# A change to a kernel

A Trainium2 kernel in raw Bass. Each change is traced through the code before it is run; then its result is given, and at the end why.

## The inputs

From the reference program:

~~~python
kernel_name = 'mk_gnn_preln_d2_gnn_r16_19786e'
_drawn_inputs = setup_inputs
def setup_inputs(seed: int=0):
    np.random.seed(seed)
    _w = jnp.asarray
    def _rec_inputs():
        import jax
        import jax.numpy as jnp
        _gk = jax.random.key(seed)
        x = -0.0001978 + 0.9998 * jax.random.normal(jax.random.fold_in(_gk, 1), (6250, 128), jnp.float32)
        _s = jax.random.randint(jax.random.fold_in(_gk, 2), (100000,), 0, 6250, jnp.int32)
        _d = jax.random.randint(jax.random.fold_in(_gk, 3), (100000,), 0, 6250, jnp.int32)
        _loop = jnp.arange(6250, dtype=jnp.int32)
        src = jnp.concatenate([_s, _d, _loop])
        dst = jnp.concatenate([_d, _s, _loop])
        _o = jnp.argsort(dst, stable=True)
        src = src[_o]
        dst = dst[_o]
        return (x, src, dst)
    x, src, dst = _rec_inputs()
    def _L0_gnn_setup():
        import jax, jax.numpy as jnp
        import numpy as np
        N_NODES = 3125
        N_EDGES = 50000
        D_MODEL = 128
        N_HEAD = 8
        key = jax.random.key(seed)
        k_e, k_x, k_q, k_k, k_v = jax.random.split(key, 5)
        bound = float(np.sqrt(6.0 / (D_MODEL + D_MODEL)))
        return {'edge_index': jax.random.randint(k_e, (2, N_EDGES), 0, N_NODES, dtype=jnp.int64), 'embeds': jax.random.normal(k_x, (N_NODES, D_MODEL), dtype=jnp.float32), 'Wq': jax.random.uniform(k_q, (D_MODEL, D_MODEL), jnp.float32, -bound, bound), 'Wk': jax.random.uniform(k_k, (D_MODEL, D_MODEL), jnp.float32, -bound, bound), 'Wv': jax.random.uniform(k_v, (D_MODEL, D_MODEL), jnp.float32, -bound, bound), 'gamma': jnp.ones((D_MODEL,), jnp.float32), 'beta': jnp.zeros((D_MODEL,), jnp.float32), 'n_head': N_HEAD}
    _L0_gnn_all = _L0_gnn_setup()
    _L0_gnn_in = {k: v for k, v in _L0_gnn_all.items() if k in ('Wq', 'Wk', 'Wv', 'gamma', 'beta')}
    del _L0_gnn_all
    def _L1_gnn_setup():
        import jax, jax.numpy as jnp
        import numpy as np
        N_NODES = 2500
        N_EDGES = 40000
        D_FEAT = 128
        key = jax.random.key(seed)
        k1, k2, k3, k4 = jax.random.split(key, 4)
        x = jax.random.normal(k1, (N_NODES, D_FEAT), dtype=jnp.float32)
        beta = jax.random.uniform(k2, (1,), dtype=jnp.float32)
        row = jax.random.randint(k3, (N_EDGES,), 0, N_NODES)
        col = (row + 1 + jax.random.randint(k4, (N_EDGES,), 0, N_NODES - 1)) % N_NODES
        edge_index = jnp.stack([row, col]).astype(jnp.int64)
        return {'x': x, 'beta': beta, 'edge_index': edge_index}
    _L1_gnn_all = _L1_gnn_setup()
    _L1_gnn_in = {k: v for k, v in _L1_gnn_all.items() if k in ('beta',)}
    del _L1_gnn_all
    return {'x': x, 'src': src, 'dst': dst, 'L0_gnn_Wq': _L0_gnn_in['Wq'], 'L0_gnn_Wk': _L0_gnn_in['Wk'], 'L0_gnn_Wv': _L0_gnn_in['Wv'], 'L0_gnn_gamma': _L0_gnn_in['gamma'], 'L0_gnn_beta': _L0_gnn_in['beta'], 'L1_gnn_beta': _L1_gnn_in['beta']}
def setup_inputs(seed=0):
    import zlib
    import numpy as np
    out = dict(_drawn_inputs(seed))
    spreads = {'L0_gnn_gamma': (1.0, 0.2), 'L0_gnn_beta': (0.0, 0.1)}
    factors = {}
    for name, (base, spread) in spreads.items():
        noise = np.random.default_rng([zlib.crc32(name.encode()), seed]).standard_normal(out[name].shape)
        drawn = base * np.exp(spread * noise) if base else spread * noise
        out[name] = jnp.asarray(drawn.astype(out[name].dtype))
    for name, factor in factors.items():
        out[name] = (out[name] * factor).astype(out[name].dtype)
    return out
~~~

## The kernel

This version passes the check below. Parts that the changes do not touch are left out, as marked.

~~~python
import concourse.bass as bass
from concourse import mybir
from contextlib import ExitStack
P = 128
N = 6250
D = 128
HEADS = 8
HD = D // HEADS
E = 206250
NBLK = (N + P - 1) // P
NPAD = NBLK * P
NBUK = NBLK + 1
TAIL = N - (NBLK - 1) * P
LASTB = NBLK - 1
STEP = 10
CHUNK = 90
SPC = CHUNK // STEP
SIGN_AT, STAGE_AT, ROWS_AT, ADDR_AT, HOT_AT, ROWI_AT = 1, 3, 5, 7, 3, 8
WHOLE_AT = (1,)
MULTIPLIED = CHUNK // STEP - len(WHOLE_AT)
TURN_AT, PROJECT_AT, MEANS_AT, SQUARES_AT = (0, 4), (2, 6), (5, 6, 7), 9
LEAD, PEEL = 2, 2
QT = 2
CSTORE = 3
NCHUNK = 18
COLS = NCHUNK * CHUNK
LASTROW = E - (P - 1) * COLS
PAD_SRC = P * NBLK
BATCH = 10
BATCHES = CHUNK // BATCH
BRING = 3
GT = 4
GE = GT * P
ROW = GT
CG = (P * CHUNK + NBUK * (ROW - 1) + ROW * P - 1) // (ROW * P)
ALL_ROWS = (E + NCHUNK * NBLK * (ROW - 1)) // ROW
GROUPS = (ALL_ROWS + NBLK * (P - 1)) // P
ROOM = GROUPS + NCHUNK * CG
NT = GT * GROUPS
PACK = 256
# ... lines 41 to 47 stand in the diff
f32 = mybir.dt.float32
bf16 = mybir.dt.bfloat16
i32 = mybir.dt.int32
ALU = mybir.AluOpType
ACT = mybir.ActivationFunctionType
AX_X = mybir.AxisListType.X
ds = bass.ds
def need(eng, semaphore, value):
    if isinstance(value, int) and value <= 0:
        return
    eng.wait_ge(semaphore, value)
class Chain:
    def __init__(self, eng, semaphore):
        self.eng, self.semaphore, self.count = eng, semaphore, 0
    def __call__(self, instruction):
        self.count += 1
        instruction.then_inc(self.semaphore, 1)
        self.eng.wait_ge(self.semaphore, self.count)
def over(ap, n):
    return ap.unsqueeze(2).broadcast_to((ap.shape[0], ap.shape[1], n))
def under(ap, n):
    return ap.unsqueeze(1).broadcast_to((ap.shape[0], n, ap.shape[1]))
def sort_and_project(nc, mem, dram, ins):
    src, dst, x, wq, wk, wv, gamma, beta, cos_beta = ins
    with ExitStack() as ctx:
        def sb(name, shape, dt=f32):
            return ctx.enter_context(nc.sbuf_tensor(name, shape, dt))
        def sem(name):
            return ctx.enter_context(nc.semaphore(name))
        iota, ident, x_sb, q_sb = mem["iota"], mem["ident"], mem["x"], mem["q"]
        h_sb = mem["h"][:, 0:NBLK * D].rearrange("p (t f) -> p t f", f=D)
        slots, loc_f, blkid, gb_sb, cb_sb = mem["slots"], mem["loc"], mem["blkid"], mem["gb"], mem["cb"]
        PS = mem["psum"]
# ... lines 81 to 96 left out
        row_no = mem["slot_words"][:, 0:CG * P].bitcast(f32)
        hot_words = mem["acc"][:, 0:3 * NBUK * CHUNK // 2].bitcast(bf16)
        hot = hot_words[:, 0:2 * NBUK * CHUNK].rearrange("p (r b c) -> p r b c", r=2, c=CHUNK)
        bucket_no = hot_words[:, 2 * NBUK * CHUNK:3 * NBUK * CHUNK].rearrange("p (b c) -> p b c", c=CHUNK)
        start = sb("start", [P, CG * P], bf16)
        iota_g = start[:, 0:2 * GROUPS].bitcast(f32)
        ge = start[:, 2 * GROUPS:3 * GROUPS]
# ... lines 104 to 127 left out
        rows = sb("rows", [NBUK, NCHUNK])
        before = sb("before", [NBUK, NCHUNK])
        first = sb("first", [NBUK, NCHUNK])
# ... lines 131 to 158 left out
        s_hot = sem("s_hot")
# ... lines 160 to 178 left out
        s_row = [sem("s_row0"), sem("s_row1")]
# ... lines 180 to 210 left out
        block = ctx.enter_context(nc.Block())
# ... lines 212 to 236 left out
        def _(sp):
# ... lines 238 to 251 left out
            sp.dma_start(cnt[:, :].rearrange("b (k j) -> b k j", j=STEP),
                         dram["counts"].rearrange("k (b j) -> b k j", j=STEP)).then_inc(s_cntb, 16)
# ... lines 254 to 258 left out
            for r in range(2):
                sp.dma_start(offrow[:, r:r + 1, :], dram["offs"][:, r:r + 1, :]).then_inc(s_row[r], 16)
            def stores(t, r):
                for half in range(2):
                    tiles = tiles_of(t, r, half)
                    if tiles:
                        s, first_tile, n = tiles
                        sp.wait_ge(s_hnow, s + 1)
                        sp.dma_start(h_sb[:, ds(first_tile, n), :], h_now[:, half, 0:n, :]).then_inc(s_hd[half], 16)
# ... lines 268 to 274 left out
            def loads(t, r):
                if not (isinstance(t, int) and t == NCHUNK // 2 - 1):
                    sp.wait_ge(s_rank, SPC * (2 * t + r) + 1)
                    sp.dma_start(offrow[:, r:r + 1, :], dram["offs"][:, ds(2 * t + r + 2, 1), :]).then_inc(s_row[r], 16)
# ... lines 279 to 288 left out
        def _(pool):
# ... lines 290 to 292 left out
            nc.gpsimd.memset(ident[:, :], 0.0).then_inc(s_pool, 1)
# ... lines 294 to 336 left out
        def _(pe):
# ... lines 338 to 340 left out
            for ch in range(NCHUNK):
                pe.wait_ge(s_hot, ch + 1)
                need(pe, s_cntrow, ch - 3)
                for m in range(SPC):
                    last = nc.tensor.matmul(cnt_ps[ch % 4], ones_b[:, :], hot[:, ch % 2, :, m * STEP:(m + 1) * STEP],
                                            start=(m == 0), stop=(m == SPC - 1))
                last.then_inc(s_cnt, 1)
            pe.wait_ge(s_gcount, 2)
            nc.tensor.matmul(base_ps, tri[0:NBUK, 0:NBUK], bk[:, 1:2], start=True, stop=True)
            nc.tensor.matmul(first_ps, tri[0:NBUK, 0:NBUK], rows[:, :], start=True, stop=True).then_inc(s_base, 1)
# ... lines 351 to 355 left out
            def rank(t, r, m):
                ch = 2 * t + r
                need(pe, s_ranked, SPC * ch + m)
                if m == 0:
                    pe.wait_ge(s_hot, NCHUNK + ch + 1)
                    pe.wait_ge(s_row[r], 16 * t + 16)
# ... lines 362 to 367 left out
            def rows_of(t, r):
# ... lines 369 to 372 left out
                for g in range(CG):
                    last = nc.tensor.matmul(row_ps[:, 3 * g:3 * g + 3], start[0:NBUK, g * P:(g + 1) * P],
                                            step_b[:, ds(ch, 1), :].rearrange("p o k -> p (o k)"),
                                            start=True, stop=True)
                last.then_inc(s_rows, 1)
            def project(tiles, half, turn):
                s, first_tile, n = tiles
                if turn:
                    pe.wait_ge(s_hnow, s + 1)
                    need(pe, s_hTc, s)
                    for k in range(n):
                        last = nc.tensor.transpose(hT_ps[:, k * P:(k + 1) * P], h_now[:, half, k, :], ident[:, :])
                    last.then_inc(s_hT, 1)
                else:
# ... lines 387 to 390 left out
                    for k in range(n):
                        last = nc.tensor.matmul(qkv_ps[k], hT[:, k * P:(k + 1) * P], w_sb[:, :], start=True, stop=True)
                    last.then_inc(s_qkv, 1)
            def chunk(t, r):
                ch, following, next_but_one = 2 * t + r, after(t, r, 1), after(t, r, 2)
                need(pe, s_stage, ch - 1)
                for b in range(BATCHES):
# ... lines 398 to 411 left out
                    for c in range(BATCH):
                        last = nc.tensor.matmul(place_ps[r], to_part[:, k, c, :], to_place[:, k, c, :],
# ... lines 414 to 426 left out
        def _(act):
# ... lines 428 to 431 left out
            def squares(a, b):
                act.wait_ge(s_mean, len(MEANS_AT))
                for t in range(a, min(b, NBLK)):
                    nc.scalar.activation(q_sb[:, t, :], x_sb[:, t, :], ACT.Square, bias=stat[:, 0, t:t + 1],
                                         accum_out=stat[:, 1, t:t + 1]).then_inc(s_sq, 1)
# ... lines 437 to 460 left out
            def chunk(t, r):
                ch, following = 2 * t + r, after(t, r, 1)
                act.wait_ge(s_pknow, ch + 1)
                for b in range(BATCHES):
                    k, q = b % BRING, BATCHES * ch + b
                    for half in range(2):
                        tiles = tiles_of(t, r, half)
                        if tiles and b == TURN_AT[half]:
# ... lines 469 to 471 left out
                            for tile in range(n):
                                last = nc.scalar.activation(
# ... lines 474 to 477 left out
                    if b not in WHOLE_AT:
                        act.wait_ge(s_equal, q + 1)
                        for c in range(BATCH):
                            last = nc.scalar.activation(to_place[:, k, c, :], is_place[:, k, :, c], ACT.Copy,
# ... lines 482 to 509 left out
        def _(dve):
# ... lines 511 to 604 left out
            def total(t, r, m):
                k, q = (SPC * r + m) % 2, SPC * (2 * t + r) + m
                dve.wait_ge(s_ranked, q + 1)
                nc.vector.reduce_sum(pos_f[:, m * STEP:(m + 1) * STEP],
                                     ranked[:, k, :].rearrange("p (c b) -> p c b", c=STEP),
                                     AX_X).then_inc(s_pos, 1)
            def row_numbers(t, r):
                dve.wait_ge(s_rows, 2 * t + r + 1)
                nc.vector.reduce_sum(row_f[:, :], row_ps.rearrange("p (g k) -> p g k", k=3), AX_X).then_inc(s_rowsread, 1)
            def split(t, r):
# ... lines 615 to 624 left out
                tt(place_b[:, r, :], pos_g[:, :], pos_s[:, :], ALU.add).then_inc(s_split, 1)
            def addresses(t, r):
                ch = 2 * t + r
                dve.wait_ge(s_rowsread, ch + 1)
                stt(row_i[:, 0, :], row_f[:, :], 0.5, rho[:, :], ALU.mult, ALU.add).then_inc(s_rowi, 1)
# ... lines 630 to 634 left out
                stt(addr[:, r, :], row_i[:, 1, :], float(ROOM), row_i[:, 2, :],
                    ALU.mult, ALU.add).then_inc(s_addr, 1)
            def chunk(t, r):
                ch, following, next_but_one = 2 * t + r, after(t, r, 1), after(t, r, 2)
                dve.wait_ge(s_split, 5 * ch + 5)
                for b in range(BATCHES):
                    k, q, col = b % BRING, BATCHES * ch + b, BATCH * b
                    dve.wait_ge(s_used, q + 1)
                    tt(is_place[:, k, :, :], under(place_b[:, r, col:col + BATCH], CG * ROW),
                       place_no[:, :, :], ALU.is_equal).then_inc(s_equal, 1)
                    if following:
                        pick(*following, b)
                    if b in WHOLE_AT:
                        dve.wait_ge(s_equal, q + 1)
                        dve.wait_ge(s_pknow, ch + 1)
                        tt(to_place[:, k, :, :].rearrange("p c n -> p n c"), is_place[:, k, :, :],
                           under(pk_now[:, r, col:col + BATCH], CG * ROW), ALU.mult).then_inc(s_whole, 1)
                    tt(to_part[:, k, :, :], over(pos_r[:, r, col:col + BATCH], P),
                       under(iota[:, :], BATCH), ALU.is_equal).then_inc(s_topart, 1)
# ... lines 654 to 679 left out
            nc.vector.tensor_copy(blkid[:, :], gid[:, :]).then_inc(s_gidread, 1)
# ... lines 681 to 688 left out
def walk(eng, step, ring, first=-2, drain=4, peel=1):
    whole = (GROUPS - ring) // ring
    for i in range(first, peel * ring):
        step(i, i % ring, i // ring)
    with eng.Fori(peel, whole) as t:
        for u in range(ring):
            step(ring * t + u, u, t)
    for i in range(ring * whole, GROUPS + drain):
        step(i, i % ring, i // ring)
def inside(g):
    return not isinstance(g, int) or 0 <= g < GROUPS
def block_of(eng, blkid, g):
    return eng.value_load(blkid[0:1, ds(g, 1)], min_val=0, max_val=LASTB)
def gather_groups(pool, ring, table, G, idx, s_idx, s_read, s_gat, s_go):
    def step(i, u, t):
# ... lines 704 to 712 left out
    walk(pool, step, ring, first=0, drain=0)
def rows_of_groups(sp, ring, row_loc, s_read, s_row, dram):
    def step(i, u, t):
        if inside(i):
            need(sp, s_read, i - ring + 1)
            sp.dma_start(row_loc[:, u % ring, :], dram["loc_rows"][ds(i, 1), :].broadcast_to((P, GE))).then_inc(s_row[u % ring], 16)
    walk(sp, step, ring, first=0, drain=0)
def layer0_edges(nc, mem, dram):
    with ExitStack() as ctx:
        def sb(name, shape, dt=f32):
            return ctx.enter_context(nc.sbuf_tensor(name, shape, dt))
        def sem(name):
            return ctx.enter_context(nc.semaphore(name))
        iota, ident, q_sb = mem["iota"], mem["ident"], mem["q"]
        slots, loc_f, blkid, acc = mem["slots"], mem["loc"], mem["blkid"], mem["acc"]
        acc = acc[:, 0:NBLK * AW0]
        part_no = mem["part_no"]
        PS = mem["psum"]
        G = sb("kv_rows", [P, RING0, GT, 2 * D])
        idx = sb("idx_ring", [P, RING0, GT], i32)
        hot = sb("hot0", [P, NEAR, GE])
        hotT = sb("hotT0", [P, NEAR, GE])
        row_loc = sb("row_loc0", [P, NEAR, GE], bf16)
        by_tile = sb("by_tile", [P, SLABS, P], bf16)
        prod = sb("prod0", [P, GE])
# ... lines 738 to 740 left out
        Q_ps = [PS[:, 512 * k:512 * k + GE] for k in range(NEAR)]
        S_ps = [PS[:, 512 * k:512 * k + AW0] for k in range(NEAR, 2 * NEAR)]
# ... lines 743 to 751 left out
        s_row = [sem(f"s_row0_{k}") for k in range(NEAR)]
        s_hot = sem("s_hot0")
        s_hotT = sem("s_hotT0")
        s_q = sem("s_q0")
        s_prod = sem("s_prod0")
# ... lines 757 to 760 left out
        s_sum = sem("s_sum0")
        s_acc = sem("s_acc0")
        block = ctx.enter_context(nc.Block())
# ... lines 764 to 767 left out
        def _(sp):
            sp.wait_ge(s_bytile, 1)
            sp.dma_start(loc_tiles[0:whole * P, :].rearrange("(k t) e -> t k e", t=P), by_tile[:, 0:whole, :]).then_inc(s_stored, 16)
            sp.wait_ge(s_bytile, 2)
            sp.dma_start(loc_tiles[whole * P:NT, :], by_tile[0:rest, whole, :]).then_inc(s_stored, 16)
            sp.wait_ge(s_stored, 32)
            rows_of_groups(sp, NEAR, row_loc, s_hotT, s_row, dram)
        @block.gpsimd
        def _(pool):
            nc.gpsimd.iota(part_no[:, :], [[0, 1]], base=0, channel_multiplier=1,
                           allow_small_or_imprecise_dtypes=True).then_inc(s_part, 1)
            gather_groups(pool, RING0, dram["kv"], G, idx, s_idx, s_vx, s_gat, s_go)
        @block.scalar
        def _(act):
            def indices(g, u):
                if inside(g):
                    nc.scalar.copy(idx[:, u, :], slots[:, ds(GT * g, GT)]).then_inc(s_idx, 1)
            for g in range(RING0):
                indices(g, g)
            act.wait_ge(s_turned, 1)
            nc.scalar.activation(by_tile[:, 0:whole, :], tile_ps[:, 0:whole, :], ACT.Copy).then_inc(s_bytile, 1)
            nc.scalar.activation(by_tile[0:rest, whole, :], tile_ps[0:rest, whole, :], ACT.Copy).then_inc(s_bytile, 1)
            def step(i, u, t):
                if inside(i):
                    v = u % NEAR
                    act.wait_ge(s_clip, i + 1)
                    need(act, s_sum, i + 1 - NEAR)
                    nc.scalar.activation(vx[:, v, :, D:AW0], clip[:, v, :].rearrange("p (j h) -> p j h", h=HEADS),
                                         ACT.Exp).then_inc(s_ex, 1)
                    indices(i + RING0, u)
            walk(act, step, RING0, first=0, drain=0)
        @block.tensor
        def _(pe):
            for k in range(SLABS):
                w = min(P, NT - k * P)
                last = nc.tensor.transpose(tile_ps[0:w, k, :], loc_f[:, k * P:k * P + w], ident[:, :])
            last.then_inc(s_turned, 1)
            pe.wait_ge(s_bytile, 2)
            def step(i, u, t):
                if inside(i + 3):
                    k = (u + 3) % NEAR
                    blk = block_of(pe, blkid, i + 3)
                    pe.wait_ge(s_hotT, i + 4)
                    need(pe, s_prod, i + 4 - NEAR)
                    for j in range(GT):
                        last = nc.tensor.matmul(Q_ps[k][:, j * P:(j + 1) * P], hotT[:, k, j * P:(j + 1) * P],
                                                q_sb[:, ds(blk, 1), :].rearrange("p o f -> p (o f)"),
                                                start=True, stop=True)
                    last.then_inc(s_q, 1)
                if inside(i - 3):
                    k = (u - 3) % NEAR
                    pe.wait_ge(s_vx, i - 2)
                    pe.wait_ge(s_hot, i - 2)
                    need(pe, s_acc, i - 2 - NEAR)
                    for j in range(GT):
                        last = nc.tensor.matmul(S_ps[k], hot[:, k, j * P:(j + 1) * P],
                                                vx[:, k, j, :], start=(j == 0), stop=(j == GT - 1))
                    last.then_inc(s_sum, 1)
            walk(pe, step, RING0, first=-3, drain=3)
        @block.vector
        def _(dve):
            nc.vector.memset(acc[:, :], 0.0).then_inc(s_zero, 1)
            dve.wait_ge(s_zero, 1)
            dve.wait_ge(s_part, 1)
            def step(i, u, t):
                if inside(i + 4):
                    k = u % NEAR
                    turn = (RING0 // NEAR) * t + u // NEAR + 1
                    dve.wait_ge(s_row[k], 16 * (turn + 1))
                    need(dve, s_q, i + 5 - NEAR)
                    nc.vector.tensor_scalar(hotT[:, k, :], row_loc[:, k, :], part_no[:, 0:1], None,
                                            ALU.is_equal).then_inc(s_hotT, 1)
                if inside(i):
                    dve.wait_ge(s_gat[u], 16 * GT * (t + 1))
                    dve.wait_ge(s_q, i + 1)
                    need(dve, s_red, i)
                    nc.vector.tensor_tensor(prod[:, :].rearrange("p (j f) -> p j f", f=D),
                                            Q_ps[u % NEAR].rearrange("p (j f) -> p j f", f=D),
                                            G[:, u, :, 0:D], ALU.mult).then_inc(s_prod, 1)
                if inside(i - 2):
# ... lines 848 to 851 left out
                    nc.vector.tensor_tensor(v[:, :, 0:D].rearrange("p j (h d) -> p j h d", d=HD),
                                            G[:, (u - 2) % RING0, :, D:2 * D].rearrange("p j (h d) -> p j h d", d=HD),
                                            v[:, :, D:AW0].unsqueeze(3).broadcast_to((P, GT, HEADS, HD)),
                                            ALU.mult).then_inc(s_vx, 1)
                if inside(i):
                    dve.wait_ge(s_prod, i + 1)
                    need(dve, s_clip, i + 1 - NEAR)
                    nc.vector.reduce_sum(att[:, u % NEAR, :],
                                         prod[:, :].rearrange("p (a d) -> p a d", d=HD), AX_X).then_inc(s_red, 1)
                if inside(i - 2):
                    nc.vector.tensor_tensor(hot[:, k, :].rearrange("p (j n) -> p j n", n=P),
                                            over(loc_f[:, ds(GT * (i - 2), GT)], P), under(iota[:, :], GT),
                                            ALU.is_equal).then_inc(s_hot, 1)
# ... lines 865 to 869 left out
                if inside(i - 5):
                    blk = block_of(dve, blkid, i - 5)
                    dve.wait_ge(s_sum, i - 4)
                    need(dve, s_acc, i - 5)
                    rows = acc[:, ds(blk * AW0, AW0)]
                    nc.vector.tensor_tensor(rows, rows, S_ps[(u - 5) % NEAR], ALU.add).then_inc(s_acc, 1)
            walk(dve, step, RING0, first=-4, drain=5)
def between_layers(nc, mem, dram):
    with ExitStack() as ctx:
        def sb(name, shape, dt=f32):
            return ctx.enter_context(nc.sbuf_tensor(name, shape, dt))
        def sem(name):
            return ctx.enter_context(nc.semaphore(name))
        x_sb, q_sb, gb, cb = mem["x"], mem["q"], mem["gb"], mem["cb"]
        h_sb = mem["h"][:, 0:NBLK * D].rearrange("p (t f) -> p t f", f=D)
        acc = mem["acc"][:, 0:NBLK * AW0].rearrange("p (t f) -> p t f", f=AW0)
        table = mem["acc"][:, 0:NBLK * TW].rearrange("p (t f) -> p t f", f=TW)
        sums = mem["h"][:, :].rearrange("p (t f) -> p t f", f=AW1)
# ... lines 888 to 899 left out
        block = ctx.enter_context(nc.Block())
        @block.sync
        def _(sp):
            sp.wait_ge(s_tab, 1)
            sp.dma_start(dram["h1"].rearrange("(t p) f -> p t f", p=P), table[:, :, :]).then_inc(s_h1, 16)
            sp.wait_ge(s_h1, 16)
        @block.scalar
        def _(act):
            for n, (centred, square) in enumerate(((q_sb, h_sb), (h_sb, q_sb), (table[:, :, 0:D], q_sb))):
                act.wait_ge(s_centred, n + 1)
                nc.scalar.activation(square[:, :, :], centred[:, :, :], ACT.Square).then_inc(s_sq, 1)
                act.wait_ge(s_var, n + 1)
                nc.scalar.activation(std[:, :], var[:, :], ACT.Sqrt).then_inc(s_std, 1)
        @block.vector
        def _(dve):
            link = Chain(dve, s_v)
            tt, ts = nc.vector.tensor_tensor, nc.vector.tensor_scalar
            def normalise(src, centred, squares, n, eps):
                link(nc.vector.reduce_sum(mean[:, :], src, AX_X))
                link(ts(mean[:, :], mean[:, :], 1.0 / D, None, ALU.mult))
                tt(centred[:, :, :], src, over(mean[:, :], D), ALU.subtract).then_inc(s_centred, 1)
                dve.wait_ge(s_sq, n)
                link(nc.vector.reduce_sum(var[:, :], squares[:, :, :], AX_X))
                ts(var[:, :], var[:, :], 1.0 / D, eps, ALU.mult, ALU.add).then_inc(s_var, 1)
                dve.wait_ge(s_std, n)
                link(nc.vector.reciprocal(rstd[:, :], std[:, :]))
            link(ts(rden[:, :, :], acc[:, :, D:AW0], 1e-8, None, ALU.add))
            link(nc.vector.reciprocal(rden[:, :, :], rden[:, :, :]))
            heads = "p t (h d) -> p t h d"
            link(tt(q_sb[:, :, :].rearrange(heads, d=HD), acc[:, :, 0:D].rearrange(heads, d=HD),
                    rden[:, :, :].unsqueeze(3).broadcast_to((P, NBLK, HEADS, HD)), ALU.mult))
            link(tt(q_sb[:, :, :], q_sb[:, :, :], h_sb[:, :, :], ALU.add))
            normalise(q_sb[:, :, :], q_sb, h_sb, 1, 1e-6)
            link(tt(q_sb[:, :, :], q_sb[:, :, :], over(rstd[:, :], D), ALU.mult))
            link(tt(q_sb[:, :, :], q_sb[:, :, :], under(gb[:, 0, :], NBLK), ALU.mult))
            link(tt(q_sb[:, :, :], q_sb[:, :, :], under(gb[:, 1, :], NBLK), ALU.add))
            link(tt(x_sb[:, :, :], x_sb[:, :, :], q_sb[:, :, :], ALU.add))
            normalise(x_sb[:, :, :], h_sb, q_sb, 2, 1e-5)
            link(tt(h_sb[:, :, :], h_sb[:, :, :], over(rstd[:, :], D), ALU.mult))
            nc.vector.memset(table[:, :, D:D + 1], 1.0)
            ts(table[:, :, 0:D], h_sb[:, :, :], 0.0, None, ALU.max).then_inc(s_centred, 1)
            dve.wait_ge(s_sq, 3)
            nc.vector.reduce_sum(var[:, :], q_sb[:, :, :], AX_X).then_inc(s_var, 1)
            dve.wait_ge(s_std, 3)
            link(ts(std[:, :], std[:, :], 1e-30, None, ALU.max))
            link(nc.vector.reciprocal(rstd[:, :], std[:, :]))
            nc.vector.tensor_copy(table[:, :, D + 1:TW], rstd[:, :].unsqueeze(2)).then_inc(s_tab, 1)
            link(ts(mean[:, :], rstd[:, :], cb[:, 0:1], None, ALU.mult))
            link(tt(q_sb[:, :, :], table[:, :, 0:D], over(mean[:, :], D), ALU.mult))
            link(ts(cb[:, 1:2], cb[:, 0:1], -1.0, None, ALU.mult))
            link(tt(cb[:, 2:3], cb[:, 0:1], cb[:, 1:2], ALU.max))
            link(ts(cb[:, 1:2], cb[:, 2:3], 1.01, 1e-3, ALU.mult, ALU.add))
            link(nc.vector.tensor_copy(sums[:, :, :], table[:, :, 0:AW1]))
            link(tt(var[:, :], var[:, :], rstd[:, :], ALU.mult))
            link(tt(var[:, :], var[:, :], mean[:, :], ALU.mult))
            link(ts(mem["top"][:, :], var[:, :], cb[:, 1:2], None, ALU.add))
def layer1_edges(nc, mem, dram):
    with ExitStack() as ctx:
        def sb(name, shape, dt=f32):
            return ctx.enter_context(nc.sbuf_tensor(name, shape, dt))
        def sem(name):
# ... lines 961 to 999 stand in the diff
        s_logit = sem("s_logit")
        s_hotl = sem("s_hotl")
        s_L = sem("s_L")
        s_gmax = sem("s_gmax")
        s_newtop = sem("s_newtop")
        s_fall = sem("s_fall")
        s_top = sem("s_top")
        s_corr = sem("s_corr")
        s_E = sem("s_E")
        s_below = sem("s_below")
        s_wgt = sem("s_wgt")
        s_hotw = sem("s_hotw")
# ... lines 1012 to 1017 stand in the diff
        @block.scalar
        def _(act):
            def indices(g, u):
                if inside(g):
                    nc.scalar.copy(idx[:, u, :], slots[:, ds(GT * g, GT)]).then_inc(s_idx, 1)
            for g in range(RING1):
                indices(g, g)
            def scaled(out, u, scale):
                for j in range(GT):
                    last = nc.scalar.activation(out[:, j * P:(j + 1) * P], hot[:, u, :, j],
# ... lines 1028 to 1164 stand in the diff
        s_v = ctx.enter_context(nc.semaphore("s_v2"))
        s_res = ctx.enter_context(nc.semaphore("s_res"))
        s_out = ctx.enter_context(nc.semaphore("s_out"))
        x_sb, q_sb = mem["x"], mem["q"]
        acc = mem["h"][:, :].rearrange("p (t f) -> p t f", f=AW1)
        half = LASTB // 2
        block = ctx.enter_context(nc.Block())
        @block.vector
        def _(dve):
            link = Chain(dve, s_v)
            sums = acc[:, :, D:AW1].rearrange("p t o -> p (t o)")
            link(nc.vector.reciprocal(den[:, :], sums))
            for a, b in ((0, half), (half, NBLK)):
                link(nc.vector.tensor_tensor(q_sb[:, a:b, :], acc[:, a:b, 0:D], over(den[:, a:b], D), ALU.mult))
                nc.vector.tensor_tensor(q_sb[:, a:b, :], q_sb[:, a:b, :], x_sb[:, a:b, :], ALU.add).then_inc(s_res, 1)
        @block.sync
        def _(sp):
            sp.wait_ge(s_res, 1)
            sp.dma_start(out[0:half * P, :].rearrange("(t p) f -> p t f", p=P), q_sb[:, 0:half, :]).then_inc(s_out, 16)
            sp.wait_ge(s_res, 2)
            sp.dma_start(out[half * P:LASTB * P, :].rearrange("(t p) f -> p t f", p=P),
                         q_sb[:, half:LASTB, :]).then_inc(s_out, 16)
            sp.dma_start(out[LASTB * P:N, :], q_sb[0:TAIL, LASTB, :]).then_inc(s_out, 16)
            sp.wait_ge(s_out, 48)
_INS = ["x", "src", "dst", "L0_gnn_Wq", "L0_gnn_Wk", "L0_gnn_Wv", "L0_gnn_gamma", "L0_gnn_beta", "L1_gnn_beta"]
def program(nc, x, src, dst, wq, wk, wv, gamma, beta, cos_beta, out):
    dram = {
# ... lines 1192 to 1194 left out
        "loc_rows": nc.dram_tensor("loc_rows", (GROUPS, GE), bf16).ap(),
# ... lines 1196 to 1198 left out
    with ExitStack() as ctx:
        def sb(name, shape, dt=f32):
            return ctx.enter_context(nc.sbuf_tensor(name, shape, dt))
        mem = {
            "iota": sb("iota", [P, P]),
            "part_no": sb("part_no", [P, 1]),
            "ident": sb("ident", [P, P]),
            "x": sb("x_sb", [P, NBLK, D]),
            "h": sb("h_sb", [P, NBLK * AW1]),
            "q": sb("q_sb", [P, NBLK, D]),
            "slot_words": sb("slot_words", [P, 2 * NT], i32),
            "blkid": sb("blkid", [1, GROUPS], i32),
            "acc": sb("acc", [P, max(NBLK * AW0, 3 * CHUNK * NBUK // 2)]),
# ... lines 1212 to 1214 left out
            "psum": ctx.enter_context(nc.psum_tensor("psum", [P, 4096], f32)),
        }
        mem["slots"] = mem["slot_words"][:, 0:NT]
        mem["loc"] = mem["slot_words"][:, NT:2 * NT].bitcast(f32)
        sort_and_project(nc, mem, dram, (src, dst, x, wq, wk, wv, gamma, beta, cos_beta))
        layer0_edges(nc, mem, dram)
        between_layers(nc, mem, dram)
        layer1_edges(nc, mem, dram)
        finish(nc, mem, out)
# ... lines 1224 to 1236 left out
~~~

## The check

Each version is built for the chip and then run in the instruction-level simulator with its race detector on. The run must end, and the outputs must be finite and agree with the reference within bounds. A version can fail by a data race, a semaphore race, a deadlock, NaN or inf, wrong values, a read of memory that it has not written, or a refusal by the build. The simulator fills memory that was never written with NaN and refuses most reads of bytes that still belong to an earlier tile.

## Change 1, to the kernel above

~~~diff
--- before.py
+++ after.py
@@ -41,7 +41,9 @@
 RING0 = 8
 NEAR = 4
 SLABS = -(-NT // P)
-RING1 = 8
+RING1 = 12
+SOON = 4
+TRIO = 3
 AW0 = D + HEADS
 AW1 = D + 1
 TW = D + 2
@@ -961,39 +963,38 @@
             return ctx.enter_context(nc.semaphore(name))
         iota, ident, q_sb = mem["iota"], mem["ident"], mem["q"]
         slots, loc_f, blkid, cb = mem["slots"], mem["loc"], mem["blkid"], mem["cb"]
+        part_no = mem["part_no"]
         acc = mem["h"]
+        hotT = mem["acc"][:, 0:RING1 * GE].rearrange("p (r e) -> p r e", e=GE)
         PS = mem["psum"]
         G = sb("h_rows", [P, RING1, GT, TW])
         idx = sb("idx_ring1", [P, RING1, GT], i32)
         loc_b = sb("loc_b", [P, NT], bf16)
         iota_j = sb("iota_j", [P, P, GT], bf16)
+        row_loc = sb("row_loc1", [P, SOON, GE], bf16)
         hot = sb("hot1", [P, RING1, P, GT], bf16)
-        ident_b = sb("ident_b", [P, P], bf16)
-        hotT = sb("hotT1", [P, RING1, GE])
         prod = sb("prod1", [P, GE])
-        cosb = sb("cosb", [P, 2, GT])
+        cosb = sb("cosb", [P, SOON, GT])
         logit = sb("logit", [P, RING1, GT])
-        hotl = sb("hotl", [P, 2, GE])
-        hotw = sb("hotw", [P, 2, GE])
+        hotl = sb("hotl", [P, TRIO, GE])
+        hotw = sb("hotw", [P, TRIO, GE])
         gmax = sb("gmax", [P, 1])
         top = mem["top"]
         newtop = sb("newtop", [P, RING1])
-        fall = sb("fall", [P, 2])
+        fall = sb("fall", [P, SOON])
         corr = sb("corr", [P, RING1])
-        below = sb("below", [P, 2, GT])
-        wgt = sb("wgt", [P, 2, GT])
-        T_ps = [PS[:, 512 * k:512 * k + GE // 2].bitcast(bf16) for k in (0, 1)]
-        Q_ps = [PS[:, 512 * k:512 * k + GE] for k in (2, 3)]
-        S_ps = [PS[:, 512 * k:512 * k + AW1] for k in (4, 5)]
-        L_ps = PS[:, 512 * 6:512 * 6 + GE]
-        E_ps = PS[:, 512 * 7:512 * 7 + GT]
+        below = sb("below", [P, SOON, GT])
+        wgt = sb("wgt", [P, SOON, GT])
+        Q_ps = [PS[:, 512 * k:512 * k + GE] for k in (0, 1, 2)]
+        L_ps = [PS[:, 512 * k:512 * k + GE] for k in (3, 4, 5)]
+        S_ps = [PS[:, 512 * 6 + AW1 * k:512 * 6 + AW1 * (k + 1)] for k in range(TRIO)]
+        E_ps = [PS[:, 512 * 7 + GT * k:512 * 7 + GT * (k + 1)] for k in range(SOON)]
         s_idx = sem("s_idx1")
         s_gat = [sem(f"s_gat1_{k}") for k in range(RING1)]
         s_go = sem("s_go1")
-        s_identb = sem("s_identb")
+        s_row = [sem(f"s_row1_{k}") for k in range(SOON)]
         s_locb = sem("s_locb")
         s_hot = sem("s_hot1")
-        s_T = sem("s_T1")
         s_hotT = sem("s_hotT1")
         s_q = sem("s_q1")
         s_prod = sem("s_prod1")
@@ -1012,6 +1013,9 @@
         s_sum = sem("s_sum1")
         s_acc = sem("s_acc1")
         block = ctx.enter_context(nc.Block())
+        @block.sync
+        def _(sp):
+            rows_of_groups(sp, SOON, row_loc, s_hotT, s_row, dram)
         @block.gpsimd
         def _(pool):
             gather_groups(pool, RING1, dram["h1"], G, idx, s_idx, s_sum, s_gat, s_go)
@@ -1028,137 +1032,135 @@
                                                 ACT.Copy, scale=scale[:, j:j + 1])
                 return last
             def step(i, u, t):
-                if inside(i - 1):
-                    act.wait_ge(s_logit, i)
-                    need(act, s_L, i - 2)
-                    scaled(hotl[:, (u + 1) % 2, :], (u - 1) % RING1, logit[:, (u - 1) % RING1, :]).then_inc(s_hotl, 1)
-                if inside(i + 2):
-                    act.wait_ge(s_T, i + 3)
-                    need(act, s_E, i + 3 - RING1)
-                    nc.scalar.activation(hotT[:, (u + 2) % RING1, :], T_ps[u % 2], ACT.Copy).then_inc(s_hotT, 1)
-                if inside(i - 2):
-                    act.wait_ge(s_fall, i - 1)
-                    need(act, s_acc, i - 1 - RING1)
-                    w = (u - 2) % RING1
-                    nc.scalar.activation(corr[:, w:w + 1], fall[:, u % 2:u % 2 + 1], ACT.Exp).then_inc(s_corr, 1)
-                if inside(i - 3):
-                    p = (u + 1) % 2
-                    act.wait_ge(s_below, i - 2)
-                    nc.scalar.activation(wgt[:, p, :], below[:, p, :], ACT.Exp).then_inc(s_wgt, 1)
                 if inside(i):
                     act.wait_ge(s_prod, i + 1)
                     need(act, s_below, i + 1 - RING1)
-                    need(act, s_hotl, i + 1 - RING1)
-                    nc.scalar.activation(logit[:, u, :], cosb[:, u % 2, :], ACT.Identity,
+                    nc.scalar.activation(logit[:, u, :], cosb[:, u % SOON, :], ACT.Identity,
                                          bias=cb[:, 1:2]).then_inc(s_logit, 1)
                     indices(i + RING1, u)
-                if inside(i - 3):
-                    act.wait_ge(s_wgt, i - 2)
-                    need(act, s_sum, i - 4)
-                    scaled(hotw[:, p, :], (u - 3) % RING1, wgt[:, p, :]).then_inc(s_hotw, 1)
-            walk(act, step, RING1, drain=3, peel=2)
+                if inside(i - 7):
+                    k = (u - 7) % SOON
+                    act.wait_ge(s_below, i - 6)
+                    nc.scalar.activation(wgt[:, k, :], below[:, k, :], ACT.Exp).then_inc(s_wgt, 1)
+                if inside(i - 1):
+                    act.wait_ge(s_logit, i)
+                    act.wait_ge(s_hot, i)
+                    need(act, s_L, i - TRIO)
+                    scaled(hotl[:, (u - 1) % TRIO, :], (u - 1) % RING1,
+                           logit[:, (u - 1) % RING1, :]).then_inc(s_hotl, 1)
+                if inside(i - 7):
+                    act.wait_ge(s_wgt, i - 6)
+                    need(act, s_sum, i - 6 - TRIO)
+                    scaled(hotw[:, (u - 7) % TRIO, :], (u - 7) % RING1, wgt[:, k, :]).then_inc(s_hotw, 1)
+                if inside(i - 5):
+                    act.wait_ge(s_fall, i - 4)
+                    nc.scalar.activation(corr[:, (u - 5) % RING1:(u - 5) % RING1 + 1],
+                                         fall[:, (u - 5) % SOON:(u - 5) % SOON + 1], ACT.Exp).then_inc(s_corr, 1)
+            walk(act, step, RING1, first=0, drain=7)
         @block.tensor
         def _(pe):
-            pe.wait_ge(s_identb, 1)
             def step(i, u, t):
-                if inside(i + 1):
-                    blk = block_of(pe, blkid, i + 1)
-                    pe.wait_ge(s_hotT, i + 2)
-                    need(pe, s_prod, i)
+                if inside(i + 2):
+                    k = (u + 2) % TRIO
+                    blk = block_of(pe, blkid, i + 2)
+                    pe.wait_ge(s_hotT, i + 3)
+                    need(pe, s_prod, i + 3 - TRIO)
                     for j in range(GT):
-                        last = nc.tensor.matmul(Q_ps[(u + 1) % 2][:, j * P:(j + 1) * P],
-                                                hotT[:, (u + 1) % RING1, j * P:(j + 1) * P],
+                        last = nc.tensor.matmul(Q_ps[k][:, j * P:(j + 1) * P],
+                                                hotT[:, (u + 2) % RING1, j * P:(j + 1) * P],
                                                 q_sb[:, ds(blk, 1), :].rearrange("p o f -> p (o f)"),
                                                 start=True, stop=True)
                     last.then_inc(s_q, 1)
-                if inside(i - 1):
-                    pe.wait_ge(s_hotl, i)
-                    need(pe, s_gmax, i - 1)
+                if inside(i - 2):
+                    k = (u - 2) % TRIO
+                    pe.wait_ge(s_hotl, i - 1)
+                    need(pe, s_gmax, i - 1 - TRIO)
                     for j in range(GT):
-                        last = nc.tensor.transpose(L_ps[:, j * P:(j + 1) * P],
-                                                   hotl[:, (u + 1) % 2, j * P:(j + 1) * P], ident[:, :])
+                        last = nc.tensor.transpose(L_ps[k][:, j * P:(j + 1) * P],
+                                                   hotl[:, k, j * P:(j + 1) * P], ident[:, :])
                     last.then_inc(s_L, 1)
-                if inside(i + 2):
-                    pe.wait_ge(s_hot, i + 3)
-                    need(pe, s_hotT, i + 1)
+                if inside(i - 5):
+                    k = (u - 5) % SOON
+                    n = (u - 5) % RING1
+                    pe.wait_ge(s_newtop, i - 4)
+                    need(pe, s_below, i - 4 - SOON)
                     for j in range(GT):
-                        last = nc.tensor.transpose(T_ps[u % 2][:, j * P:(j + 1) * P],
-                                                   hot[:, (u + 2) % RING1, :, j], ident_b[:, :])
-                    last.then_inc(s_T, 1)
-                if inside(i - 2):
-                    pe.wait_ge(s_newtop, i - 1)
-                    need(pe, s_below, i - 2)
+                        last = nc.tensor.matmul(E_ps[k][:, j:j + 1], hotT[:, n, j * P:(j + 1) * P],
+                                                newtop[:, n:n + 1], start=True, stop=True)
+                    last.then_inc(s_E, 1)
+                if inside(i - 8):
+                    k = (u - 8) % TRIO
+                    pe.wait_ge(s_hotw, i - 7)
+                    need(pe, s_acc, i - 7 - TRIO)
                     for j in range(GT):
-                        last = nc.tensor.matmul(E_ps[:, j:j + 1], hotT[:, (u - 2) % RING1, j * P:(j + 1) * P],
-                                                newtop[:, (u - 2) % RING1:(u - 2) % RING1 + 1],
-                                                start=True, stop=True)
-                    last.then_inc(s_E, 1)
-                if inside(i - 4):
-                    pe.wait_ge(s_hotw, i - 3)
-                    need(pe, s_acc, i - 5)
-                    for j in range(GT):
-                        last = nc.tensor.matmul(S_ps[u % 2], hotw[:, u % 2, j * P:(j + 1) * P],
-                                                G[:, (u - 4) % RING1, j, 0:AW1],
+                        last = nc.tensor.matmul(S_ps[k], hotw[:, k, j * P:(j + 1) * P],
+                                                G[:, (u - 8) % RING1, j, 0:AW1],
                                                 start=(j == 0), stop=(j == GT - 1))
                     last.then_inc(s_sum, 1)
-            walk(pe, step, RING1, drain=4)
+            walk(pe, step, RING1, first=-2, drain=8)
         @block.vector
         def _(dve):
-            nc.vector.tensor_copy(ident_b[:, :], ident[:, :]).then_inc(s_identb, 1)
             nc.vector.tensor_copy(loc_b[:, :], loc_f[:, :]).then_inc(s_locb, 1)
             nc.vector.tensor_copy(iota_j[:, :, :], over(iota[:, :], GT)).then_inc(s_locb, 1)
             dve.wait_ge(s_locb, 2)
             def step(i, u, t):
-                if inside(i - 2):
-                    blk = block_of(dve, blkid, i - 2)
-                    w = (u - 2) % RING1
-                    v = u % 2
+                if inside(i - 4):
+                    blk = block_of(dve, blkid, i - 4)
+                    w = (u - 4) % RING1
+                    v = (u - 4) % SOON
                     old, new = top[:, ds(blk, 1)], newtop[:, w:w + 1]
-                if inside(i + 2):
-                    need(dve, s_hotw, i + 3 - RING1)
-                    need(dve, s_T, i + 3 - RING1)
-                    nc.vector.tensor_tensor(hot[:, (u + 2) % RING1, :, :], under(loc_b[:, ds(GT * (i + 2), GT)], P),
-                                            iota_j[:, :, :], ALU.is_equal).then_inc(s_hot, 1)
-                if inside(i - 2):
-                    dve.wait_ge(s_L, i - 1)
-                    nc.vector.reduce_max(gmax[:, :], L_ps, AX_X).then_inc(s_gmax, 1)
+                if inside(i - 7):
+                    k = (u - 7) % SOON
+                    dve.wait_ge(s_E, i - 6)
+                    need(dve, s_wgt, i - 6 - SOON)
+                    nc.vector.tensor_tensor(below[:, k, :], logit[:, (u - 7) % RING1, :], E_ps[k],
+                                            ALU.subtract).then_inc(s_below, 1)
+                if inside(i - 4):
+                    dve.wait_ge(s_L, i - 3)
+                    nc.vector.reduce_max(gmax[:, :], L_ps[(u - 4) % TRIO], AX_X).then_inc(s_gmax, 1)
                 if inside(i):
                     dve.wait_ge(s_gat[u], 16 * GT * (t + 1))
                     dve.wait_ge(s_q, i + 1)
-                    need(dve, s_logit, i - 1)
+                    need(dve, s_logit, i + 1 - SOON)
                     need(dve, s_prod, i)
                     for j in range(GT):
-                        last = nc.vector.scalar_tensor_tensor(prod[:, j * P:(j + 1) * P], Q_ps[u % 2][:, j * P:(j + 1) * P],
+                        last = nc.vector.scalar_tensor_tensor(prod[:, j * P:(j + 1) * P],
+                                                              Q_ps[u % TRIO][:, j * P:(j + 1) * P],
                                                               G[:, u, j, D + 1:TW], G[:, u, j, 0:D], ALU.mult,
-                                                              ALU.mult, accum_out=cosb[:, u % 2, j:j + 1])
+                                                              ALU.mult, accum_out=cosb[:, u % SOON, j:j + 1])
                     last.then_inc(s_prod, 1)
-                if inside(i - 2):
-                    dve.wait_ge(s_gmax, i - 1)
-                    need(dve, s_top, i - 2)
-                    need(dve, s_E, i - 1 - RING1)
+                if inside(i - 4):
+                    dve.wait_ge(s_gmax, i - 3)
+                    need(dve, s_top, i - 4)
                     nc.vector.tensor_tensor(new, old, gmax[:, :], ALU.max).then_inc(s_newtop, 1)
-                if inside(i - 2):
-                    dve.wait_ge(s_newtop, i - 1)
-                    need(dve, s_corr, i - 3)
+                if inside(i):
+                    need(dve, s_hotw, i + 1 - RING1)
+                    nc.vector.tensor_tensor(hot[:, u, :, :], under(loc_b[:, ds(GT * i, GT)], P),
+                                            iota_j[:, :, :], ALU.is_equal).then_inc(s_hot, 1)
+                if inside(i - 4):
+                    dve.wait_ge(s_newtop, i - 3)
+                    need(dve, s_corr, i - 3 - SOON)
                     nc.vector.tensor_tensor(fall[:, v:v + 1], old, new, ALU.subtract).then_inc(s_fall, 1)
-                if inside(i - 3):
-                    dve.wait_ge(s_E, i - 2)
-                    need(dve, s_wgt, i - 4)
-                    nc.vector.tensor_tensor(below[:, (u + 1) % 2, :], logit[:, (u - 3) % RING1, :], E_ps,
-                                            ALU.subtract).then_inc(s_below, 1)
-                if inside(i - 2):
-                    dve.wait_ge(s_fall, i - 1)
+                if inside(i + 4):
+                    k = u % SOON
+                    turn = (RING1 // SOON) * t + u // SOON + 1
+                    dve.wait_ge(s_row[k], 16 * (turn + 1))
+                    need(dve, s_E, i + 5 - RING1)
+                    nc.vector.tensor_scalar(hotT[:, (u + 4) % RING1, :], row_loc[:, k, :], part_no[:, 0:1], None,
+                                            ALU.is_equal).then_inc(s_hotT, 1)
+                if inside(i - 4):
+                    dve.wait_ge(s_fall, i - 3)
                     nc.vector.tensor_tensor(old, old, new, ALU.max).then_inc(s_top, 1)
-                if inside(i - 5):
-                    blk5 = block_of(dve, blkid, i - 5)
-                    dve.wait_ge(s_sum, i - 4)
-                    dve.wait_ge(s_corr, i - 4)
-                    need(dve, s_acc, i - 5)
-                    rows = acc[:, ds(blk5 * AW1, AW1)]
-                    w5 = (u - 5) % RING1
-                    nc.vector.scalar_tensor_tensor(rows, rows, corr[:, w5:w5 + 1], S_ps[(u + 1) % 2],
+                if inside(i - 10):
+                    n = (u - 10) % RING1
+                    blk10 = block_of(dve, blkid, i - 10)
+                    dve.wait_ge(s_sum, i - 9)
+                    dve.wait_ge(s_corr, i - 9)
+                    need(dve, s_acc, i - 10)
+                    rows = acc[:, ds(blk10 * AW1, AW1)]
+                    nc.vector.scalar_tensor_tensor(rows, rows, corr[:, n:n + 1], S_ps[(u - 10) % TRIO],
                                                    ALU.mult, ALU.add).then_inc(s_acc, 1)
-            walk(dve, step, RING1, drain=5, peel=2)
+            walk(dve, step, RING1, first=-4, drain=10)
 def finish(nc, mem, out):
     with ExitStack() as ctx:
         den = ctx.enter_context(nc.sbuf_tensor("den", [P, NBLK], f32))
~~~

### Trace

1. Hunks in order.
 - Constants: `RING1` 8→12; `SOON = 4` and `TRIO = 3` are new.
 - Buffers: `hotT` moves onto `mem["acc"]`; `row_loc` and `part_no` come in; `ident_b`, `T_ps` go. `Q_ps` takes banks 0-2, `L_ps` 3-5, three `S_ps` share bank 6, four `E_ps` share bank 7.
 - Semaphores: `s_row` ×4 added; `s_identb`, `s_T` removed.
 - A sync block calls `rows_of_groups`.
 - ACT: order and lags change, and `need(act, s_hotl…)` and `need(act, s_acc…)` on `corr` go.
 - PE: lags become +2, -2, -5, -8; the hot transpose goes.
 - DVE: `hotT` is built by compare; lags become +4, -4, -7, -10; `need(dve, s_E…)` before `newtop` goes.

2. Loop bounds. `ALL_ROWS` is (206250+2646)//4 = 52224, and `GROUPS` is (52224+6223)//128 = 456. In `walk`, `whole` is 444//12 = 37, so the head covers i up to 11, the loop 12..443, the tail 444 on. With t≥1 the smallest i-10 is 2; the largest i+4 is 447 and i+12 is 455. All are in range. DVE drain 10 retires group 455 at i=465. Both 3 and 4 divide 12, so `(u - 8) % TRIO` is the group modulo 3 in every trip.

3. Space and operands. `mem["acc"]` has max(6664, 6750) = 6750 words and `hotT` takes 12·512 = 6144. Pool growth is G +8320, hot +4096, row_loc +4096, hotl/hotw +4096, less 16384+256 bytes: about 4 KiB net. Printed persistent tensors are near 120 KB and this layer's near 61 KB, well below about 208 KiB. The new compare takes bf16 rows and an fp32 `[P,1]` scalar in SBUF, legal for VectorE.

4. Who writes the new reads? `part_no` is written by the iota in `layer0_edges`, and that layer's DVE waits on `s_part`. `loc_rows` is filled there through `loc_tiles`, with `sp.wait_ge(s_stored, 32)`. The old `table` in `mem["acc"]` is stored to `h1` with `sp.wait_ge(s_h1, 16)` before its block ends, and its last vector reads precede the final `link`. `hotT` therefore overlays dead data.

5. Row ring. At i=-4, u=8, t=-1: `turn` = -3+2+1 = 0, so slot 0 waits for 16. At i=0 `turn` = 1, 32 for group 4 in slot 0. At i=12 `turn` = 4, 80 for group 16, its fifth load. The sync side waits `s_hotT >= i - 3`, so one DMA is in flight per slot semaphore. No mixed increment can satisfy a wait.

6. Slot waits.
 - `hotT` group i+4 replaces i-8; `s_E >= i - 7` covers it, and Q for that group precedes its E on the in-order PE.
 - `Q_ps` group i+2 replaces i-1: `s_prod >= i`.
 - `L_ps` group i-2 replaces i-5: `s_gmax >= i - 4`.
 - `E_ps` group i-5 replaces i-9: `s_below >= i - 8`.
 - `S_ps` group i-8 replaces i-11: `s_acc >= i - 10`.
 - `hotl` uses `s_L >= i - 3`, `hotw` uses `s_sum >= i - 9`.
 - `cosb`, `fall` and `below` use counts i-3, i-7 and i-10. Each equals the old occupant plus one.

7. Do the removed waits leave a hole? `newtop` group i-4 replaces i-16; DVE has waited for `s_E` through group i-7 in the same step. `logit` needs `hotl` of i-12 finished; `s_below` for i-12 follows E, newtop, gmax, L and hotl. `corr` group g replaces g-12, read by acc at DVE step g-2; step g-1 waits `s_acc` for it, before `fall` of g at step g+4. `wgt` reuse is covered by the previous step's `s_sum` wait, which implies that older `hotw` finished. All close.

8. Can it deadlock? DVE step i needs L(i-4) and Q(i) from PE step i-2. That step needs hotT(i) from DVE step i-4, and hotl(i-4) from ACT step i-3, which needs prod(i-3). E(i-7), also at PE step i-2, needs newtop(i-7) from step i-3. S(i-10) there needs hotw(i-10) from ACT i-3 and below(i-10) from DVE i-3. Gather group i has to free G slot i-12; its S is at PE step i-4. The body of `gather_groups` is left out, but it receives `s_sum` for this. No cycle appears.

9. Do the PSUM accumulation bits break? Three S groups share bank 6, and `start=(j == 0)` clears bits over the whole bank. PE issues the four matmuls of one group consecutively, so no other `start` to bank 6 falls inside a group, and finished data is not cleared. E and Q matmuls are single with `start=True`. Values are unharmed by this.

10. Is bank 7 kept to one engine at a time? PE at i writes `E_ps[k]` for g = i-5 after `s_newtop >= g+1` and `s_below >= g-3`. Those leave below(g-2) and below(g-1) unfinished, and both read bank 7 on DVE. Take g=20: PE needs newtop 20 (DVE step 24) and below counts up to 17. DVE step 25 opens with `below` of group 18, whose `s_E >= 19` is long met. Nothing orders that read with the write of E(20): one is `E_ps[2]`, the other `E_ps[0]`, disjoint columns but the same 2 KiB bank and all partitions. The Trainium skill's PSUM page states that TensorE writing and VectorE reading one bank and quadrant collide even at disjoint columns, and that the guard must be by bank.

11. Bank 6 likewise. PE writes S(g) after `s_acc >= g - 2`, so acc of g-2 and g-1 may still be reading `S_ps` in bank 6. For g=20, S(20) waits `s_hotw >= 21` and acc count 18. That `hotw` needs below(20), from DVE step 27; acc(18) comes at step 28 and waits only `s_sum >= 19` and `s_corr >= 19`. The accumulate and the four 129-column matmuls can run together. The old code gave each rotating S its own bank, 4 and 5, and a single E its own bank with `need(pe, s_below, i - 2)`, which held back the next E. The new layout drops that separation, and no other wait restores it.

12. Weighing: slots, counts, lags, bounds and space close. The exposed places are bank 7 (`E_ps` against `below`) and bank 6 (`S_ps` against the accumulate), unordered by semaphores and met over 456 groups. Whether they coincide in a given schedule depends on timing, and whether disjoint columns are reported depends on how the detector treats a bank. The forecast is a PSUM bank conflict, with a pass still plausible because every byte is ordered.

Verdict before the run: it fails with a data race (chance of passing: 42 in 100).

### Result

The version failed with a data race.

~~~text
PsumBankConflict: PSUM bank conflict (core 0): DVE READ(psum) and the earlier PE WRITE(psum) both use PSUM bank 7, partitions 0-31, and nothing orders them: the earlier instruction is PE instruction #6349 and engine DVE is only synchronized with PE instructions through #6337.
Prior Instruction I-8753 :  PE Matmult out=[dt.float32@psum_set+3591:[[4096, 128], [1, 1]]] in=[dt.float32@newtop_set+1:[[12, 128], [1, 1]], dt.float32@acc_set+896:[[6750, 128], [1, 128]]] start_tensor_calc=True stop_tensor_calc=True tile_size=(128, 128) tile_position=(0, 0)  update:S[s_E]++1
Current Instruction I-10187 : DVE TensorTensor wait:S[s_E]>=1 out=[dt.float32@below_set:[[16, 128], [1, 4]]] in=[dt.float32@logit_set:[[48, 128], [1, 4]], dt.float32@psum_set+3584:[[4096, 128], [1, 4]]] op=AluOpType.subtract  update:S[s_below]++1
~~~

## Trying a fix

Step 10 found it: PE #6349 writes column 3591, `E_ps[1]` for group 1, while the DVE subtract reads `E_ps[0]` from 3584, synchronized only through #6337. Step 11 names bank 6's twin. Both PE waits must count the preceding group's read.

~~~diff
--- before.py
+++ after.py
@@ -1084,5 +1084,5 @@
                     n = (u - 5) % RING1
                     pe.wait_ge(s_newtop, i - 4)
-                    need(pe, s_below, i - 4 - SOON)
+                    need(pe, s_below, i - 5)
                     for j in range(GT):
                         last = nc.tensor.matmul(E_ps[k][:, j:j + 1], hotT[:, n, j * P:(j + 1) * P],
@@ -1092,5 +1092,5 @@
                     k = (u - 8) % TRIO
                     pe.wait_ge(s_hotw, i - 7)
-                    need(pe, s_acc, i - 7 - TRIO)
+                    need(pe, s_acc, i - 8)
                     for j in range(GT):
                         last = nc.tensor.matmul(S_ps[k], hotw[:, k, j * P:(j + 1) * P],
~~~

E(i-5) now follows below(i-6), and S(i-8) follows acc(i-9), so each shared bank alternates between PE and DVE. The new risk is deadlock: PE step i waits for DVE step i+1, but that step needs PE only through step i-1, and ACT and gather work lies further back. `Q_ps` and `L_ps` keep one bank per slot. No space is added; a fault hidden behind the first remains possible. Chance of passing: 88 in 100.

The patched version passed the check.

The run confirms that the two edits order banks 6 and 7 well enough for the check; the patched version was not run on a chip. The patch cures the fault. It gives up letting PE write E or S ahead of the preceding group's DVE read, so the extra column slots no longer buy that overlap. The bank 6 edit was not tested alone. The forecast's place for gather work rests on the left-out part of `gather_groups`.

## Why change 1 failed

The deciding rule, which the check enforces and the Trainium skill's PSUM page gives, is that two engines on one bank and quadrant need ordering, even at disjoint columns. Before the change, alternate S groups had separate banks and the one E bank was guarded by a wait for the preceding `below`. By that page an overlap on a chip raises an error and spoils reads; not run there.

The trace in hindsight. The forecast was right, and step 10 decided it. Its example sets the write of E(20) against the read of `below` for group 18, two groups back. The message reports the nearer pair that the step also names, `below(g-1)` against E(g), with g = 1. Step 12 left open whether disjoint columns would be reported; the result settles that they are, since the check asks for ordering by bank. Step 11's second fault, the three `S_ps` in bank 6 against the accumulate, is real by the code but was not the one reported; the patched version orders it with `need(pe, s_acc, i - 8)`. Step 11 says that acc(18) waits only for `s_sum` and `s_corr`. It also waits for DVE's own count by `need(dve, s_acc, i - 10)`, which does not order it against PE's write of S(20), so the step's conclusion stands.

To carry over. When a change packs several rotating PSUM slots into one bank, recount each reuse wait against every outstanding read or write by another engine of that bank in the same quadrants, not only against the slot's own previous occupant.
